# A change to a kernel

A Trainium2 kernel in raw Bass. Each change is traced through the code before it is run; then its result is given, and at the end why.

## The inputs

The reference program's inputs, by name, type and shape:

~~~text
x: float32 [8, 256, 128]
ctx_1024: float32 [8, 512, 128]
mask_SxS2_bk1: bool [256, 512]
L0_attn_Wq: float32 [128, 128]
L0_attn_bq: float32 [128]
L0_attn_Wk: float32 [128, 128]
L0_attn_bk: float32 [128]
L0_attn_Wv: float32 [128, 128]
L0_attn_bv: float32 [128]
L0_attn_Wo: float32 [128, 128]
L0_attn_bo: float32 [128]
L0_xattn_q_w: float32 [128, 128]
L0_xattn_q_b: float32 [128]
L0_xattn_k_w: float32 [128, 128]
L0_xattn_k_b: float32 [128]
L0_xattn_v_w: float32 [128, 128]
L0_xattn_v_b: float32 [128]
L0_xattn_o_w: float32 [128, 128]
L0_xattn_o_b: float32 [128]
L0_ffn_Wg: float32 [128, 8]
L0_ffn_bg: float32 [8]
L0_ffn_We: float32 [8, 128, 128]
L0_ffn_be: float32 [8, 128]
L1_attn_w_in: float32 [384, 128]
L1_attn_b_in: float32 [384]
L1_attn_w_out: float32 [128, 128]
L1_attn_b_out: float32 [128]
L1_xattn_Wq: float32 [128, 128]
L1_xattn_Wk: float32 [128, 128]
L1_xattn_Wv: float32 [128, 128]
L1_xattn_Wo: float32 [128, 128]
L1_xattn_lambda_param: float32 []
L1_xattn_ln1_g: float32 [128]
L1_xattn_ln1_b: float32 [128]
L1_xattn_ln2_g: float32 [128]
L1_xattn_ln2_b: float32 [128]
L1_xattn_ffn_w1: float32 [128, 512]
L1_xattn_ffn_b1: float32 [512]
L1_xattn_ffn_w2: float32 [512, 128]
L1_xattn_ffn_b2: float32 [128]
L1_ffn_w_up: float32 [512, 128]
L1_ffn_w_down: float32 [128, 512]
~~~

## The kernel

This version passes the check below. Parts that the changes do not touch are left out, as marked.

~~~python
from contextlib import ExitStack
from dataclasses import dataclass, field
import numpy as np
import concourse.bass as bass
from concourse import mybir
F32 = mybir.dt.float32
BF16 = mybir.dt.bfloat16
U8 = mybir.dt.uint8
ALU = mybir.AluOpType
ACT = mybir.ActivationFunctionType
AX = mybir.AxisListType
P = 128
B, S, D, SK = 8, 256, 128, 512
TQ, TK = S // P, SK // P
NE, FF = 8, 512
FC = FF // P
PARTS = 3
Q_OF = (0, 0, 0, 1, 2, 1)
K_OF = (1, 2, 0, 0, 0, 1)
NPROD = len(Q_OF)
NEG_MAX = -1.0e30
NEG_EXP = -3.0e38
LN_EPS, DEN_EPS, RMS_EPS = 1e-5, 1e-6, 1e-8
VW = 32
ZROWS = 2
HEADS = (16, 16, 16, 8)
HD = tuple(D // h for h in HEADS)
KEYS = (S, SK, S, SK)
GROUPS = tuple(h // 4 for h in HEADS)
# ... lines 30 to 36 stand in the diff
WIDE_ROWS = 64 + HALF_ROWS
LANES, SLOTS, WIDES, OUTS, OB, QN, MROWS = 3, 3, 2, 3, 1, 3, 4
CHAIN_OF = ("to0", "to1", "to2", "to3", "end")
PHASE_OF = {"to0": 0, "to1": 1, "to2": 2, "to3": 3}
ENGINES = ("pe", "act", "dve", "pool", "sp")
SEEN = 0.15
MAX_PE, MAX_DVE = (0, 0.23, 0.22, 0.23), (0, 0.68, 0.72, 0.62)
EXP_PE, EXP_BY, AV_PE = (0.3, 0.46, 0.36, 0.3), (0.62, 0.6, 0.5, 0.6), (1.2, 1.0, 0.8, 1.0)
NM_POOL, TURN_PE, TURN_DVE, KEEP_ACT = 1.2, 0.22, 0.28, 0.58
# ... lines 46 to 52 stand in the diff
    return [("dve", "stats" + n, 0.8, before), ("pool", "root" + n, 1.6, ("stats" + n,)), ("act", "rows" + n, 0.8, ("root" + n,)),
            ("pe", "turned" + n, 0.28, ("rows" + n,)), ("act", "turned kept" + n, 0.35, ("turned" + n,))]
def take_steps(p):
    norm = norm_steps("", () if p == 0 else ("updated",) if p != 2 else ("expert 3 kept",))
# ... lines 57 to 70 left out
    last = ("spread 0", "spread 1") if not early else ("k spread 0", "k spread 1", "q spread 0", "q spread 1")
    return steps + [("sp", "stack", 2.4, last)]
# ... lines 73 to 78 left out
for _i in range(4):
# ... lines 80 to 110 left out
class Run:
# ... lines 112 to 114 left out
    old: object = None
    new: object = None
    before: dict = field(default_factory=dict)
    last: object = None
    at: dict = field(default_factory=dict)
    spread: float = 0.0
@dataclass(eq=False)
class Event:
    kind: str
    core: object = None
    g: int = 0
    i: int = 0
# ... lines 127 to 133 stand in the diff
    never = 1e9
    free = {e: 0.0 for e in ENGINES}
    order = {e: [] for e in ENGINES}
    runs = []
    lane_free = [0.0] * LANES
    todo = [("to0", b, 0.0, None) for b in range(B)]
    slot_free, wide_free, out_free, query_free = [0.0] * SLOTS, [0.0] * WIDES, [0.0] * OUTS, [0.0] * QN
    query_of, query_before = {}, {}
    query_run = [None] * QN
    stacked, max_cores, exp_cores = [], [], []
# ... lines 144 to 147 left out
    exp_made, av_done, keep_done = [], [], []
    slot_users, wide_users, out_users = [[] for _ in range(SLOTS)], [[] for _ in range(WIDES)], [[] for _ in range(OUTS)]
    exp_queue, av_queue, keep_queue = [], [], []
    max_core = exp_core = None
    exp_next = 0
# ... lines 153 to 157 left out
    def chain_ready(run, step, t):
        _, name, _, needs = step
        last = run.last
# ... lines 161 to 181 left out
    while done < B:
        assert t < 3000, "the plan does not end"
        for l in range(LANES):
            if lane_free[l] <= t and (not by_lane[l] or FREES_LANE[by_lane[l][-1].name] in by_lane[l][-1].at):
                found = [c for c in todo if c[2] <= t]
                if found:
                    c = min(found, key=lambda c: c[1])
                    todo.remove(c)
                    name, b, _, old = c
# ... lines 191 to 200 left out
        if exp_core is None or exp_next == EXP_UNITS[exp_core.p] * GROUPS[exp_core.p]:
            found = [c for c in stacked if c not in exp_cores and (c.stacked if c.p == 0 else c.rows[0]) <= t]
            if found:
                exp_core = min(found, key=lambda c: (c.p > 0, max_cores.index(c) if c.p else c.b))
                exp_cores.append(exp_core)
                exp_next = 0
        for e in ENGINES:
# ... lines 208 to 219 left out
            if e == "pe":
                n = len(bank_used)
                bank = n < 2 or bank_used[n - 2] <= t
                if bank and turn_queue and turn_queue[0].core.nm[turn_queue[0].g] <= t:
                    found.append((RANK["turn"], 0, "turn", None, turn_queue[0]))
                elif bank and max_core and max_core.maxima < MAX_UNITS[max_core.p] * GROUPS[max_core.p]:
                    found.append((RANK["max"], 0, "max", None, None))
                u = len(exp_made)
                if exp_core and exp_next < EXP_UNITS[exp_core.p] * GROUPS[exp_core.p]:
                    g = exp_next // EXP_UNITS[exp_core.p]
                    if (u < 2 or exp_made[u - 2] <= t) and (exp_core.p == 0 or exp_core.rows[g] <= t):
# ... lines 231 to 238 stand in the diff
                if (x.core.p > 0) == (e == "act") and x.made <= t and (x.n < PROBS or (x.n - PROBS) // QUAD < len(av_done) and av_done[(x.n - PROBS) // QUAD] <= t):
                    found.append((RANK["exp"], 0, "exp", None, x))
            if e == "act" and keep_queue:
                k = keep_queue[0]
                if k.made <= t and (k.core.out >= 0 or min(out_free) <= t):
                    found.append((RANK["keep"], 0, "keep", None, k))
# ... lines 245 to 250 left out
            if e == "sp" and row_queue and row_queue[0].made <= t:
                found.append((RANK["row"], 0, "row", None, row_queue[0]))
# ... lines 253 to 255 left out
            if kind == "chain":
                _, name, us, _ = what
                at_step[e][run.lane] += 1
                order[e].append((t, Event(name, run=run)))
                end = t + us
# ... lines 261 to 307 left out
            elif kind == "max":
# ... lines 309 to 313 left out
                if ev.kind == "turn":
                    row = Event("row", ev.core, ev.g, 0, ev.n)
# ... lines 316 to 319 left out
            elif kind == "nm":
# ... lines 321 to 323 left out
                free[e] = t + NM_POOL
                ev.core.nm[ev.g] = t + NM_POOL + SEEN
            elif kind == "row":
                ev = row_queue.pop(0)
                order[e].append((t, ev))
                free[e] = t + ROW_SP * (1 if ev.core.p < 3 else 2)
                ev.core.rows[ev.g] = free[e] + ROW_LANDS
                row_landed.append(free[e] + ROW_LANDS)
            elif kind == "exp" and e == "pe":
                core, j, u = exp_core, exp_next, len(exp_made)
                ev = Event("exp", core, j // EXP_UNITS[core.p], j % EXP_UNITS[core.p], u)
                exp_next += 1
                exp_made.append(never)
                order[e].append((t, ev))
                free[e] = t + EXP_PE[core.p]
                ev.made = free[e] + SEEN
                exp_queue.append(ev)
                if exp_next == EXP_UNITS[core.p] * GROUPS[core.p] - EARLY:
                    todo.append((CHAIN_OF[core.p + 1], core.b, t, core))
# ... lines 343 to 352 stand in the diff
                order[e].append((t, ev))
                free[e] = t + EXP_BY[ev.core.p]
                exp_made[ev.n] = free[e] + SEEN
            elif kind == "av":
                ev = av_queue.pop(0)
                order[e].append((t, ev))
# ... lines 359 to 371 stand in the diff
                    ev.core.out = take(out_free)
                    out_users[ev.core.out].append(ev.core)
# ... lines 374 to 381 stand in the diff
        for run in lane:
            run.before = dict(seen)
            seen[run.name] += 1
    return order, runs, exp_cores, query_of, query_before, slot_users, wide_users, out_users
ORDER, RUNS, EXP_CORES, QUERY_OF, QUERY_BEFORE, SLOT_USERS, WIDE_USERS, OUT_USERS = plan()
MADE_BY, MADE = [], []
for _, _e in ORDER["pe"]:
# ... lines 389 to 400 stand in the diff
MROW_DMAS = (0, 2, 2, 4)
MROW_TO = [16 * sum(MROW_DMAS[e.core.p] for e in TURNS[n % MROWS:n + 1:MROWS]) for n in range(len(TURNS))]
STACK_DMAS = (4, 4, 4, 5)
SLOT_BEFORE, WIDE_BEFORE, OUT_BEFORE, STACK_TO = {}, {}, {}, {}
for _before, _users in ((SLOT_BEFORE, SLOT_USERS), (WIDE_BEFORE, WIDE_USERS), (OUT_BEFORE, OUT_USERS)):
    for _cores in _users:
        for _i, _c in enumerate(_cores):
            _before[_c] = _cores[_i - 1] if _i else None
for _cores in SLOT_USERS:
    for _i, _c in enumerate(_cores):
        STACK_TO[_c] = 16 * sum(STACK_DMAS[c.p] for c in _cores[:_i + 1])
OLD_RUN = {r.old: r for r in RUNS if r.old}
def run_before(run, names):
    run = run.last
    while run and run.name not in names:
        run = run.last
    return run
def counted(**per):
    return lambda run: sum(n * run.before[name] for name, n in per.items())
# ... lines 420 to 451 left out
def weave(lanes):
    at = [next(lane, None) for lane in lanes]
    while any(t is not None for t in at):
        i = min((t, i) for i, t in enumerate(at) if t is not None)[1]
        at[i] = next(lanes[i], None)
# ... lines 457 to 463 left out
        if e.run not in begun:
# ... lines 465 to 469 left out
def decoder(nc, x, ctxT, maskq, maskk, weights, columns, rows_in, experts_bias, out):
    with ExitStack() as ctx:
# ... lines 472 to 479 left out
        def sbs(n, name, shape, dt=F32):
            return [sb(f"{name}{i}", shape, dt) for i in range(n)]
# ... lines 482 to 485 left out
        ident = sb("ident", [P, P])
# ... lines 487 to 489 left out
        first = sb("first", [P, NE, NE])
# ... lines 491 to 495 left out
        keep = sb("keep", [P, 1])
# ... lines 497 to 500 left out
        X = sbs(B, "X", [P, TQ, D])
        QP = sbs(SLOTS, "QP", [P, 16, S], BF16)
        QW = sbs(WIDES, "QW", [P, 8, S], BF16)
        KS = sbs(SLOTS, "KS", [P, 8, SK], BF16)
        V = sbs(SLOTS, "V", [P, TK, 16, VW])
        KV = sbs(SLOTS, "KV", [P, 16, VW])
        qf = sbs(SLOTS, "qf", [P, P])
        mx = sbs(SLOTS, "mx", [P, TQ, 16])
# ... lines 509 to 515 stand in the diff
        scratch = sbs(LANES, "scratch", [P, PARTS * (S + SK)], BF16)
        hn = sbs(LANES, "hn", [P, TQ, D])
        hT = sbs(LANES, "hT", [P, S])
        An = sbs(LANES, "An", [P, TQ, D])
        stats = sbs(LANES, "stats", [P, TQ, 6])
        mv = sbs(LANES, "mv", [P, TQ, 2])
        rstd = sbs(LANES, "rstd", [P, TQ])
        nshift = sbs(LANES, "nshift", [P, TQ])
        rms = sbs(LANES, "rms", [P, TQ])
        ssum = sbs(LANES, "ssum", [P, TQ])
        rden = sbs(LANES, "rden", [P, TQ * 16])
        gl = sbs(LANES, "gl", [P, TQ, NE])
        gm = sbs(LANES, "gm", [P, TQ])
        gsum = sbs(LANES, "gsum", [P, TQ])
        grec = sbs(LANES, "grec", [P, TQ])
        gp = sbs(LANES, "gp", [P, TQ, NE])
        rank = sbs(LANES, "rank", [P, TQ, NE])
        gate = sbs(LANES, "gate", [P, TQ, NE])
# ... lines 534 to 546 left out
        bounce = [nc.dram_tensor(f"bounce{l}", (NPROD + ZROWS, P, S + SK), BF16, kind="Internal").ap() for l in range(LANES)]
        mb = psum("mb", [P, 2, 512])
        eb = psum("eb", [P, 2, 512])
        ob = psum("ob", [P, OB, 512])
        side = psum("side", [P, LANES, 512])
# ... lines 552 to 555 left out
        slot_init, values_init = sem("slot_init"), sem("values_init")
        dve_step, pool_step = sem("dve_step"), sem("pool_step")
        max_scores, max_used, nm_ready = sem("max_scores"), sem("max_used"), sem("nm_ready")
        exp_scores, av_done, out_kept = sem("exp_scores"), sem("av_done"), sem("out_kept")
# ... lines 560 to 569 left out
        an_ready, at_ready = sems(LANES, "an_ready", "at_ready")
        gexp_in, gexp_out, gate_ready, gateT_ready, experts_used = sems(LANES, "gexp_in", "gexp_out", "gate_ready", "gateT_ready", "experts_used")
        ffn_kept, acc_biased, sq_ready, rms_sum, rms_root = sems(LANES, "ffn_kept", "acc_biased", "sq_ready", "rms_sum", "rms_root")
        def w(name, lo=0, n=None):
            a, b = W_COLS[name]
            return W[:, a + lo:(a + lo + n) if n else b]
        def row(name):
            return rows[:, R_COLS[name][0]:R_COLS[name][1]]
        def c(name, i=0):
            return col[:, C_COLS[name] + i:C_COLS[name] + i + 1]
        def q_of(core, h, n=1):
            return QW[core.wide][0:WIDE_ROWS, h:h + n] if core.p == 3 else QP[core.slot][:, h:h + n]
# ... lines 582 to 588 stand in the diff
            old = SLOT_BEFORE[run.new]
            if old:
                eng.wait_ge(av_done, UNITS_TO[old])
        class Chain:
# ... lines 593 to 599 left out
            def link(self, ins, plain=False):
                self.done(ins)
                self.wait()
                if plain:
                    wait_alone(self.eng)
# ... lines 605 to 608 left out
        def _(sp):
# ... lines 610 to 616 left out
            sp.dma_start(rows[:], rows_in.to_broadcast([P, R_TOTAL])).then_inc(const_in, 16)
# ... lines 618 to 630 left out
            def spread(l, part, of, lo, n):
                at = [i for i in range(NPROD) if of[i] == part]
                every = at[1] - at[0] if len(at) > 1 else 1
                dst = bounce[l][at[0]:at[-1] + 1:every].rearrange("c p t -> p c t")[:, :, lo:lo + n]
                sp.dma_start(dst, parts[l][:, part, lo:lo + n].unsqueeze(1).to_broadcast([P, len(at), n])).then_inc(bounce_in[l], 16)
# ... lines 636 to 643 left out
            def chain_steps(run):
# ... lines 645 to 651 left out
                n, slot = KEYS[p], core.slot
                if p in (1, 3):
                    yield "ctx load"
                    last = run_before(run, ("to1", "to3"))
                    if last:
                        sp.wait_ge(lane_free[l], N_RUNS(last) + 1)
# ... lines 658 to 662 left out
                last = run_before(run, ("to0", "to1", "to2", "to3"))
                if last:
                    sp.wait_ge(stack_in[last.new.slot], STACK_TO[last.new])
# ... lines 666 to 681 left out
                sp.wait_ge(slot_init, slot + 1)
                slot_emptied(sp, run)
                if p == 3 and WIDE_BEFORE[core]:
                    sp.wait_ge(av_done, UNITS_TO[WIDE_BEFORE[core]])
                back = bounce[l].rearrange("c (d h) t -> (c d) h t", h=HEADS[p])
                for r in range(2):
                    if p == 3:
                        sp.dma_start(QW[core.wide][64 * r:64 * r + HALF_ROWS], back[HALF_ROWS * r:HALF_ROWS * (r + 1), :, 0:S]).then_inc(stack_in[slot], 16)
                        sp.dma_start(KS[slot][64 * r:64 * r + HALF_ROWS, :, 0:SK], back[HALF_ROWS * r:HALF_ROWS * (r + 1), :, S:S + n]).then_inc(stack_in[slot], 16)
                    else:
                        sp.dma_start(QP[slot][64 * r:64 * r + 64, r::2, :], back[0:64, r::2, 0:S]).then_inc(stack_in[slot], 16)
                        sp.dma_start(KS[slot][64 * r:64 * r + HALF_ROWS, :, 0:n], back[0:HALF_ROWS, r::2, S:S + n]).then_inc(stack_in[slot], 16)
                if p == 3:
                    sp.dma_start(QW[core.wide][HALF_ROWS:64], back[NPROD * 16:NPROD * 16 + 16, :, 0:S]).then_inc(stack_in[slot], 16)
            def row_of_maxima(e):
# ... lines 697 to 700 left out
                sp.wait_ge(stack_in[core.slot], STACK_TO[core])
                if core.p == 3:
                    for j in range(4):
                        at = HALF_ROWS + 2 * PARTS * (j % 2)
                        sp.dma_start(QW[core.wide][at:at + PARTS, 4 * g + j, :], row_[PARTS * j:PARTS * (j + 1), :]).then_inc(mrow_in[ring], 16)
                else:
                    for r in range(2):
                        at = 64 * r + HALF_ROWS
                        sp.dma_start(QP[core.slot][at:at + MAX_ROWS, 4 * g + r:4 * g + 4:2, :],
                                     row_[:].unsqueeze(1).to_broadcast([MAX_ROWS, 2, S])).then_inc(mrow_in[ring], 16)
# ... lines 711 to 713 left out
        def _(pool):
            chain = Chain(pool, pool_step)
            link, done = chain.link, chain.done
            G = nc.gpsimd
# ... lines 718 to 740 left out
            G.memset(ssum[0][:], 0.0).then_inc(pool_const, 2)
# ... lines 742 to 749 left out
            def shift(run):
                l = run.lane
                link(G.tensor_scalar(nshift[l][:], mv[l][:, :, 0], -1.0, None, ALU.mult))
                G.tensor_tensor(nshift[l][:], nshift[l][:], rstd[l][:], ALU.mult).then_inc(ln_shift[l], 1)
            def split_keys(run, n):
# ... lines 755 to 757 left out
                G.tensor_copy(parts[l][:, 1, S:S + n], xs[l][:, S:S + n]).then_inc(k_part[l], 1)
                pool.wait_ge(k_part[l], parts_before + 2)
                G.tensor_tensor(parts[l][:, 2, S:S + n], xs[l][:, S:S + n], parts[l][:, 1, S:S + n], ALU.subtract).then_inc(k_part[l], 1)
            def take(run, p, k):
# ... lines 762 to 765 left out
                if p == 0:
                    yield "qf"
                    pool.wait_ge(xs_ready[l], N_TO0(run) + 1)
                    G.tensor_copy(qf[run.new.slot][:], xs[l][:, P:2 * P]).then_inc(qf_ready[l], 1)
# ... lines 770 to 775 left out
            def bias(run, p):
# ... lines 777 to 781 left out
                G.tensor_tensor(X[b][:], X[b][:], row(f"o{p}").unsqueeze(1).to_broadcast([P, TQ, D]), ALU.add).then_inc(x_biased[b], 1)
            def chain_steps(run):
# ... lines 784 to 799 left out
                else:
                    yield "biased"
                    pool.wait_ge(x_updated[b], 4)
                    G.tensor_tensor(X[b][:], X[b][:], row("ln2_b").unsqueeze(1).to_broadcast([P, TQ, D]), ALU.add).then_inc(x_biased[b], 1)
# ... lines 804 to 807 left out
                    G.tensor_tensor(An[l][:], qn_of[b][:], row("ffn2").unsqueeze(1).to_broadcast([P, TQ, D]), ALU.add).then_inc(acc_biased[l], 1)
# ... lines 809 to 814 left out
                    link(G.tensor_tensor(rms[l][:], rms[l][:], constant[:, 3, :], ALU.add))
                    link(power(rms[l][:], rms[l][:], 2))
                    link(G.tensor_tensor(rstd[l][:], rms[l][:], rstd[l][:], ALU.mult))
# ... lines 818 to 821 left out
                    link(G.tensor_tensor(rms[l][:], rms[l][:], constant[:, 3, :], ALU.add))
                    power(rms[l][:], rms[l][:], 2).then_inc(rms_root[l], 1)
            def minus_maxima(e):
                slot, g = e.core.slot, e.g
                pool.wait_ge(max_used, e.n + 3)
                m = mx[slot][:, :, 4 * g:4 * g + 4]
                r = nmr[slot][:, :, 4 * g:4 * g + 4]
                n = [nm[slot][:, :, 4 * g:4 * g + 4, a] for a in range(PARTS)]
                done(G.tensor_scalar(n[0], m, -1.0, None, ALU.mult))
                link(G.tensor_scalar(r, m, -1.0, None, ALU.mult))
                link(G.tensor_tensor(r, r, n[0], ALU.subtract))
                link(G.tensor_copy(n[1], r))
                G.tensor_tensor(n[2], r, n[1], ALU.subtract).then_inc(nm_ready, 1)
            def values():
# ... lines 836 to 842 stand in the diff
            pe.wait_ge(pool_const, 2)
            def turn(run, k, src):
                l = run.lane
                pe.wait_ge(ln_rows[l], N_TURNS(run) + k)
                for t in range(TQ):
                    ins = nc.tensor.transpose(side[:, l, t * P:(t + 1) * P], src[:, t, :], ident[:])
                ins.then_inc(filled[l], 1)
            def take(run, p, k):
                l = run.lane
                bank = side[:, l, :]
                yield "turned"
                turn(run, k, qn_of[run.b] if p == 3 else hn[l])
# ... lines 855 to 863 left out
                for t in range(KEYS[p] // P):
                    ins = nc.tensor.matmul(bank[:, t * D:(t + 1) * D], src[:, t * P:(t + 1) * P], w(f"v{p}"), start=True, stop=True)
                ins.then_inc(filled[l], 1)
                if p == 0:
                    yield "keys"
                    pe.wait_ge(xs_ready[l], N_TO0(run) + 1)
                    nc.tensor.transpose(bank[:, 0:P], xs[l][:, S:S + P], ident[:]).then_inc(filled[l], 1)
                    yield "kv"
                    pe.wait_ge(kTM_ready[l], N_TO0(run) + 1)
                    nc.tensor.matmul(bank, kTM[l], V[run.new.slot][:, 0, :, :].rearrange("p h e -> p (h e)"), start=True, stop=True).then_inc(filled[l], 1)
# ... lines 874 to 890 stand in the diff
                for t in range(TQ):
                    ins = nc.tensor.transpose(bank[:, t * P:(t + 1) * P], An[l][:, t, :], ident[:])
                ins.then_inc(filled[l], 1)
                yield "projected"
                pe.wait_ge(at_ready[l], N_FINISH(run) + 1)
                for t in range(TQ):
                    ins = nc.tensor.matmul(bank[:, S + t * D:S + (t + 1) * D], AT[l][:, t * P:(t + 1) * P], w(f"o{p}"), start=True, stop=True)
                ins.then_inc(filled[l], 1)
            def experts(run):
                l, n = run.lane, N_TO2(run)
                bank = side[:, l, :]
                yield "turned 1"
                turn(run, 1, hn[l])
# ... lines 904 to 939 left out
            def chain_steps(run):
# ... lines 941 to 945 left out
                if name in ("to1", "to3"):
                    yield "ctx"
                    pe.wait_ge(ctx_in[l], 16 * (N_CTX(run) + 1))
                    nc.tensor.matmul(side[:, l, :], w(f"k{PHASE_OF[name]}"), cT[l][:], start=True, stop=True).then_inc(filled[l], 1)
# ... lines 950 to 984 left out
            def turn_maxima(e):
# ... lines 986 to 988 left out
                dst = mb[:, e.n % 2, :].bitcast(BF16)
# ... lines 990 to 993 left out
            def scores_for_maxima(e):
# ... lines 995 to 997 left out
                if g == 0 and i == 0:
                    pe.wait_ge(stack_in[core.slot], STACK_TO[core])
# ... lines 1000 to 1007 left out
            def scores(e):
                core, g, i, u = e.core, e.g, e.i, e.n
                p = core.p
                if g == 0 and i == 0:
                    pe.wait_ge(stack_in[core.slot], STACK_TO[core])
# ... lines 1013 to 1018 left out
                kt = i // 2
# ... lines 1020 to 1024 left out
                elif p == 2:
                    n = (S, P)[kt]
                    part = bank[:, 0:2 * n].rearrange("p (j q) -> p j q", j=2)
                    nc.tensor.matmul(part, identb[:], wink_add[:].rearrange("p a q -> p (a q)")[:, 0:n].unsqueeze(1).to_broadcast([P, 2, n]),
                                     start=True, stop=False, skip_group_check=True)
                    ins = nc.tensor.matmul(part, k_of(core, h, kt * P, P), q_of(core, h, 2)[:, :, S - n:S], start=False, stop=True, skip_group_check=True)
                elif p == 1:
                    part = bank.rearrange("p (j q) -> p j q", j=2)
                    nc.tensor.matmul(part, identb[:], maskk_add[:, kt:kt + 1, :].to_broadcast([P, 2, S]), start=True, stop=False, skip_group_check=True)
                    ins = nc.tensor.matmul(part, k_of(core, h, kt * P, P), q_of(core, h, 2), start=False, stop=True, skip_group_check=True)
                else:
                    for j in range(2):
                        ins = nc.tensor.matmul(bank[:, j * S:(j + 1) * S], k_of(core, h + j, kt * P, P), q_of(core, h + j)[:, 0, :], start=True, stop=True)
# ... lines 1038 to 1065 stand in the diff
                if e.g == 0:
                    pe.wait_ge(lane_free[core.run.lane], N_RUNS(core.run) + 1)
                pe.wait_ge(probs_by[MADE_BY[u + QUAD - 1]], MADE[u + QUAD - 1])
                for j in range(QUAD):
                    g, i = divmod(QUAD * e.g + j, EXP_UNITS[core.p])
# ... lines 1071 to 1077 left out
            program("pe", {"max": scores_for_maxima, "turn": turn_maxima, "exp": scores, "av": value_sums}, chain_steps, prelude())
        @block.scalar
        def _(act):
            act.wait_ge(const_in, 2 * 16)
            act.wait_ge(pool_const, 2)
            nc.scalar.activation(keep[:], row("lambda"), ACT.Exp, scale=1.0).then_inc(act_const, 1)
            def turned(run, what):
                l = run.lane
                act.wait_ge(filled[l], fill(run, what))
                nc.scalar.copy(hT[l][:], side[:, l, 0:S]).then_inc(hT_ready[l], 1)
# ... lines 1088 to 1096 left out
            def take(run, p, k):
# ... lines 1098 to 1100 left out
                if p == 3:
                    last = QUERY_BEFORE[run.b]
                    if last:
                        act.wait_ge(lane_free[last.lane], N_RUNS(last) + 1)
# ... lines 1105 to 1121 left out
                nc.scalar.copy(parts[l][:, 0, 0:S], xs[l][:, 0:S]).then_inc(q_part[l], 1)
                if KEYS[p] == S:
                    nc.scalar.copy(parts[l][:, 0, S:2 * S], xs[l][:, S:2 * S]).then_inc(k_part[l], 1)
                if p == 0:
                    yield "keys kept"
                    act.wait_ge(filled[l], fill(run, "keys"))
                    nc.scalar.copy(kTM[l], bank[:, 0:P]).then_inc(kTM_ready[l], 1)
            def ctx_keys(run, p):
# ... lines 1130 to 1132 left out
                nc.scalar.activation(xs[l][:, S:S + SK], side[:, l, :], ACT.Identity, bias=c("zero") if p == 3 else c(f"k{p}")).then_inc(ctx_kept[l], 1)
                act.wait_ge(ctx_kept[l], N_CTX(run) + 1)
                nc.scalar.copy(parts[l][:, 0, S:S + SK], xs[l][:, S:S + SK]).then_inc(k_part[l], 1)
            def finish(run):
# ... lines 1137 to 1139 left out
                nc.scalar.copy(AT[l][:], side[:, l, 0:S]).then_inc(at_ready[l], 1)
            def chain_steps(run):
# ... lines 1142 to 1150 left out
                elif name == "to2":
# ... lines 1152 to 1164 left out
                    nc.scalar.copy(xs[l][0:NE, S:2 * S], bank[0:NE, 0:S]).then_inc(gateT_ready[l], 1)
                    yield from take(run, 2, 2)
                else:
# ... lines 1168 to 1184 left out
                    nc.scalar.copy(xs[l][:, 0:2 * S], bank).then_inc(ffn_kept[l], 1)
# ... lines 1186 to 1193 left out
            def exponentials(e):
                core, u = e.core, e.n
                act.wait_ge(exp_scores, u + 1)
                if u >= PROBS:
                    act.wait_ge(av_done, u - PROBS + 1)
                n = 2 * P if core.p == 2 and e.i >= 2 else FF
# ... lines 1200 to 1211 stand in the diff
                for i in range(2):
                    ins = nc.scalar.activation(wtmp[:, i, :], w(("up", "down")[i]), ACT.Abs, accum_out=absum[:, i:i + 1])
                ins.then_inc(act_const, 1)
                yield 24
                act.wait_ge(ternary_ready, 1)
            program("act", {"exp": exponentials, "keep": keep_outputs}, chain_steps, prelude())
        @block.vector
        def _(dve):
# ... lines 1220 to 1222 left out
            def prelude():
                yield 0
                dve.wait_ge(pool_const, 2)
                for i in range(SLOTS):
                    V_.tensor_copy(KS[i][:], own_max[:].unsqueeze(2).to_broadcast([P, 8, SK]))
# ... lines 1228 to 1230 left out
                link(V_.tensor_scalar(maskq_add[:], maskq8, NEG_MAX, None, ALU.mult))
                link(V_.tensor_scalar(maskk_add[:], maskk8, NEG_EXP, None, ALU.mult))
                V_.tensor_reduce(own[:], head_of.rearrange("p a h -> p h a"), AX.X, ALU.add).then_inc(masks_ready, 1)
# ... lines 1234 to 1244 left out
                for i, n in enumerate(("up", "down")):
# ... lines 1246 to 1249 left out
                    link(V_.tensor_tensor(w(n), w(n), wtmp[:, i, :], ALU.add))
                V_.memset(junk[:, 0, 2:3], 0.0).then_inc(ternary_ready, 1)
                for i in range(OB):
                    V_.memset(junk[:, 0, 3 + i:4 + i], 0.0).then_inc(out_kept, 1)
# ... lines 1254 to 1266 left out
                dve.wait_ge(q_part[l], before + 2)
                V_.tensor_tensor(parts[l][:, 2, 0:S], xs[l][:, 0:S], parts[l][:, 1, 0:S], ALU.subtract).then_inc(q_part[l], 1)
            def values(run, p):
                l, slot, heads, hd, tk = run.lane, run.new.slot, HEADS[p], HD[p], KEYS[p] // P
# ... lines 1271 to 1284 stand in the diff
                l, b, slot = run.lane, run.b, run.new.slot
                yield "stats"
                if p == 0:
                    dve.wait_ge(x_in[b], 16)
                stats_of(run, X[b])
                if p == 0:
# ... lines 1291 to 1296 left out
                    V_.scalar_tensor_tensor(xs[l][:, 0:2 * S], f32_scratch[l][:, 0:2 * S], 1.0, xs[l][:, 0:2 * S], ALU.min, ALU.add).then_inc(xs_ready[l], 1)
# ... lines 1298 to 1303 left out
                    V_.tensor_tensor(KV[slot][:], side[:, l, :].rearrange("p (h e) -> p h e", h=16),
                                     own[:].unsqueeze(2).to_broadcast([P, 16, VW]), ALU.mult).then_inc(lane_free[l], 1)
# ... lines 1306 to 1308 left out
                    yield "values"
                    values(run, p)
            def finish(run, p):
                l, b, heads, hd = run.lane, run.b, HEADS[p], HD[p]
# ... lines 1313 to 1330 stand in the diff
                if p < 3:
                    dve.wait_ge(x_biased[b], p + 1)
                    V_.tensor_tensor(X[b][:], X[b][:], y, ALU.add).then_inc(x_updated[b], 1)
                    dve.wait_ge(x_updated[b], (1, 2, 4)[p])
                else:
                    link(V_.tensor_tensor(An[l][:], qn_of[b][:], y, ALU.add))
            def norm_affine(run, k, src, centred, g, dst, b_):
# ... lines 1338 to 1341 left out
                for t in range(TQ):
                    ins = V_.scalar_tensor_tensor(centred[:, t, :], src[:, t, :], mv[l][:, t, 0:1], row(g), ALU.subtract, ALU.mult)
# ... lines 1344 to 1346 left out
                for t in range(TQ):
                    ins = V_.scalar_tensor_tensor(dst[:, t, :], centred[:, t, :], rstd[l][:, t:t + 1], b_(t), ALU.mult, ALU.add)
                normed.append(ins)
            normed = []
            def experts(run):
# ... lines 1352 to 1383 left out
                V_.tensor_tensor(gate[l][:], gate[l][:], grec[l][:].unsqueeze(2).to_broadcast([P, TQ, NE]), ALU.mult).then_inc(gate_ready[l], 1)
                yield "gate bias kept"
                dve.wait_ge(filled[l], fill(run, "gate bias"))
                acc = An[l]
                V_.tensor_tensor(acc[:], X[b][:], bank[:, 0:S].rearrange("p (t d) -> p t d", t=TQ), ALU.add).then_inc(experts_used[l], 1)
                dve.wait_ge(experts_used[l], n * 4 + 1)
                dve.wait_ge(gate_ready[l], n + 1)
                for i in range(4):
# ... lines 1392 to 1394 left out
                    for e in range(4):
                        last = half_ == 1 and e == 3
# ... lines 1397 to 1405 left out
            def chain_steps(run):
# ... lines 1407 to 1418 left out
                else:
# ... lines 1420 to 1434 left out
                    V_.tensor_scalar(ssum[l][:], bank[:, S:S + TQ], 1.0 / FF, None, ALU.mult).then_inc(rms_sum[l], 1)
# ... lines 1436 to 1440 left out
            def maxima(e):
                core, g, i = e.core, e.g, e.i
                slot = core.slot
# ... lines 1444 to 1464 left out
            def masked_products(e):
                u = e.n
                dve.wait_ge(exp_scores, u + 1)
                if u >= PROBS:
                    dve.wait_ge(av_done, u - PROBS + 1)
                V_.tensor_tensor(probs[:, u % PROBS, :].rearrange("p (j q) -> p j q", j=4), eb[:, u % 2, :].rearrange("p (j q) -> p j q", j=4),
                                 tri[:].unsqueeze(1).to_broadcast([P, 4, P]), ALU.mult).then_inc(probs_by[0], 1)
# ... lines 1472 to 1527 left out
~~~

## The check

Each version is built for the chip and then run in the instruction-level simulator with its race detector on. The run must end, and the outputs must be finite and agree with the reference within bounds. A version can fail by a data race, a semaphore race, a deadlock, NaN or inf, wrong values, a read of memory that it has not written, or a refusal by the build. The simulator fills memory that was never written with NaN and refuses most reads of bytes that still belong to an earlier tile.

## Change 1, to the kernel above

~~~diff
--- before.py
+++ after.py
@@ -30,7 +30,7 @@
 SCALE = (1.0, 8 ** -0.5, 8 ** -0.5, 16 ** -0.5)
 MAX_UNITS = (0, 8, 4, 8)
 EXP_UNITS = (2, 8, 4, 8)
-V_AT = (8, 8, 8, 0)
+V_AT = ((8, 17), (8, 17), (8, 17), (0,))
 PROBS, QUAD, AHEAD = 8, 4, 2
 MAX_ROWS = 4 * PARTS
 HALF_ROWS = NPROD * 8
@@ -46,7 +46,7 @@
 ROW_SP, ROW_LANDS, STACK_LANDS, SPREAD_LANDS, CTX_LANDS = 0.6, 2.2, 7.0, 3.0, 3.5
 EARLY, X_LANDS = 8, 9.0
 def finish_steps(p):
-    return [("pe", "outputs", (1.8, 1.8, 1.8, 1.0)[p], ()), ("pool", "biased", 0.75, ()),
+    return [("pe", "outputs", 0.65, ()), ("pool", "biased", 0.75, ()),
             ("dve", "scaled", 0.95, ("outputs",)), ("pe", "scaled turned", 0.28, ("scaled",)), ("act", "scaled kept", 0.3, ("scaled turned",)),
             ("pe", "projected", 0.5, ("scaled kept",)), ("dve", "updated", 0.45, ("projected", "biased"))]
 def norm_steps(n, before):
@@ -127,7 +127,7 @@
     n: int = 0
     run: object = None
     made: float = 0.0
-    pair: int = 0
+    turn: int = 0
     first: bool = False
     last: bool = False
 def plan():
@@ -231,8 +231,7 @@
                         found.append((RANK["exp"], 0, "exp", None, None))
                 if av_queue:
                     a = av_queue[0]
-                    pair = a.pair
-                    if exp_made[QUAD * a.n + QUAD - 1] <= t and (not a.first or pair < OB or (pair - OB < len(keep_done) and keep_done[pair - OB] <= t)):
+                    if exp_made[QUAD * a.n + QUAD - 1] <= t and (not a.first or a.turn < OB or (a.turn - OB < len(keep_done) and keep_done[a.turn - OB] <= t)):
                         found.append((RANK["av"], 0, "av", None, a))
             if e in ("act", "dve") and exp_queue:
                 x = exp_queue[0]
@@ -343,10 +342,9 @@
                 elif EXP_UNITS[core.p] * GROUPS[core.p] <= EARLY and exp_next == 1:
                     todo.append((CHAIN_OF[core.p + 1], core.b, t, core))
                 if u % QUAD == QUAD - 1:
-                    per = 2 * EXP_UNITS[core.p] // QUAD
                     a = Event("av", core, j // QUAD, 0, u // QUAD)
-                    a.first, a.last = a.g % per == 0, a.g % per == per - 1
-                    a.pair = sum(GROUPS[c.p] // 2 for c in exp_cores[:-1]) + a.g // per
+                    a.first, a.last = j == QUAD - 1, exp_next == EXP_UNITS[core.p] * GROUPS[core.p]
+                    a.turn = len(exp_cores) - 1
                     av_queue.append(a)
             elif kind == "exp":
                 ev = exp_queue.pop(0)
@@ -359,13 +357,12 @@
                 free[e] = t + AV_PE[ev.core.p]
                 av_done.append(free[e] + SEEN)
                 if ev.last:
-                    k = Event("keep", ev.core, ev.g // (2 * EXP_UNITS[ev.core.p] // QUAD), 0, ev.pair)
+                    k = Event("keep", ev.core, 0, 0, ev.turn)
                     k.made = free[e] + SEEN
                     keep_queue.append(k)
-                    if k.g == GROUPS[ev.core.p] // 2 - 1:
-                        slot_free[ev.core.slot] = free[e] + SEEN
-                        if ev.core.wide >= 0:
-                            wide_free[ev.core.wide] = free[e] + SEEN
+                    slot_free[ev.core.slot] = free[e] + SEEN
+                    if ev.core.wide >= 0:
+                        wide_free[ev.core.wide] = free[e] + SEEN
             elif kind == "keep":
                 ev = keep_queue.pop(0)
                 if ev.core.out < 0:
@@ -374,8 +371,7 @@
                 order[e].append((t, ev))
                 free[e] = t + KEEP_ACT
                 keep_done.append(free[e] + SEEN)
-                if ev.g == GROUPS[ev.core.p] // 2 - 1:
-                    ev.core.kept = free[e] + SEEN
+                ev.core.kept = free[e] + SEEN
         t += 0.05
     for lane in by_lane:
         seen = {n: 0 for n in CHAIN_OF}
@@ -389,12 +385,11 @@
     if _e.kind == "exp":
         MADE_BY.append(int(_e.core.p > 0))
         MADE.append(sum(b == MADE_BY[-1] for b in MADE_BY))
-UNITS_TO, PAIRS_TO = {}, {}
-_u = _pairs = 0
-for _c in EXP_CORES:
+UNITS_TO, PHASES_TO = {}, {}
+_u = 0
+for _i, _c in enumerate(EXP_CORES):
     _u += EXP_UNITS[_c.p] * GROUPS[_c.p]
-    _pairs += GROUPS[_c.p] // 2
-    UNITS_TO[_c], PAIRS_TO[_c] = _u, _pairs
+    UNITS_TO[_c], PHASES_TO[_c] = _u, _i + 1
 TURNS = [e for _, e in ORDER["pe"] if e.kind == "turn"]
 TURN_N = {(e.core, e.g): i for i, e in enumerate(TURNS)}
 NM_N = {(e.core, e.g): i for i, e in enumerate([e for _, e in ORDER["pool"] if e.kind == "nm"])}
@@ -509,7 +504,7 @@
         nmr = sbs(SLOTS, "nmr", [P, TQ, 16])
         nm = sbs(SLOTS, "nm", [P, TQ, 16, PARTS], BF16)
         mrow = sbs(MROWS, "mrow", [MAX_ROWS, S], BF16)
-        OT = sbs(OUTS, "OT", [P, 4, S])
+        OT = sbs(OUTS, "OT", [P, 2, S])
         qn = sbs(QN, "qn", [P, TQ, D])
         cT = sbs(LANES, "cT", [P, SK])
         xs = sbs(LANES, "xs", [P, FC * S])
@@ -582,7 +577,7 @@
         def k_of(core, h, lo, n):
             return KS[core.slot][0:WIDE_ROWS, h, lo:lo + n] if core.p == 3 else KS[core.slot][:, h // 2, lo:lo + n]
         def v_of(core, t, h):
-            return V[core.slot][:].rearrange("p t h e -> p (t h) e")[:, t * HEADS[core.p] + h, :]
+            return V[core.slot][:, t, h, :]
         def wait_alone(eng):
             eng.nop(nofuse=True)
         def slot_emptied(eng, run):
@@ -836,7 +831,9 @@
                 for i in range(SLOTS):
                     yield 0.5 + 5 * i
                     link(G.memset(V[i][:], 0.0))
-                    G.memset(V[i][:, :, :, 16:17], 1.0).then_inc(values_init, 1)
+                    for j, at in enumerate(V_AT[0]):
+                        ins = G.memset(V[i][:, :, 8 * j:8 * j + 8, at + 8:at + 9], 1.0)
+                    ins.then_inc(values_init, 1)
             program("pool", {"nm": minus_maxima}, chain_steps, values())
         @block.tensor
         def _(pe):
@@ -874,17 +871,13 @@
             def finish(run, p):
                 l, o = run.lane, run.old.out
                 bank = side[:, l, :]
-                n, heads = HD[p] + 1, HEADS[p]
                 yield "outputs"
-                pe.wait_ge(out_kept, OB + PAIRS_TO[run.old])
+                pe.wait_ge(out_kept, OB + PHASES_TO[run.old])
                 if run.name in ("to1", "to3"):
                     pe.wait_ge(ctx_kept[l], N_CTX(run) + 1)
-                chosen = ident[:].rearrange("p (h e) -> p h e", e=VW)[:, :, V_AT[p]:V_AT[p] + n]
                 for t in range(TQ):
-                    for g in range(GROUPS[p]):
-                        lo = (t * heads + 4 * g) * n
-                        ins = nc.tensor.matmul(bank[:, lo:lo + 4 * n].rearrange("p (h e) -> p h e", e=n), OT[o][:, g, t * P:(t + 1) * P], chosen,
-                                               start=True, stop=True)
+                    for half in range(2):
+                        ins = nc.tensor.transpose(bank[:, (2 * t + half) * P:(2 * t + half + 1) * P], OT[o][:, half, t * P:(t + 1) * P], ident[:])
                 ins.then_inc(filled[l], 1)
                 yield "scaled turned"
                 pe.wait_ge(an_ready[l], N_FINISH(run) + 1)
@@ -1038,28 +1031,29 @@
                 ins.then_inc(exp_scores, 1)
             def values(core, g, i, u):
                 p = core.p
-                pair = PAIRS_TO[core] - GROUPS[p] // 2 + g // 2
-                bank = ob[:, pair % OB, (g % 2) * S:(g % 2 + 1) * S]
+                turn_ = PHASES_TO[core] - 1
+                bank = ob[:, turn_ % OB, (g % 2) * S:(g % 2 + 1) * S]
+                begin, end = g < 2, g >= GROUPS[p] - 2
                 pr = probs[:, u % PROBS, :]
                 kt = i // 2
                 heads = (2 * (i % 2), 2 * (i % 2) + 1)
-                if g % 2 == 0 and i == 0:
-                    pe.wait_ge(out_kept, pair + 1)
+                if g == 0 and i == 0:
+                    pe.wait_ge(out_kept, turn_ + 1)
                 if p == 0:
                     for t in range(TQ):
                         for j in heads:
                             at = ((j % 2) * TQ + t) * P
                             nc.tensor.matmul(bank[32 * j:32 * j + 32, t * P:(t + 1) * P], v_of(core, t, 4 * g + j), pr[:, at:at + P],
-                                             start=True, stop=(t == 0), skip_group_check=True)
+                                             start=begin, stop=(end and t == 0), skip_group_check=True)
                     for j in heads:
                         ins = nc.tensor.matmul(bank[32 * j:32 * j + 32, P:2 * P], KV[core.slot][:, 4 * g + j, :], qf[core.slot][:],
-                                               start=False, stop=True, skip_group_check=True)
+                                               start=False, stop=end, skip_group_check=True)
                 else:
                     n = (S, P)[kt] if p == 2 else S
                     last = 1 if p == 2 else TK - 1
                     for j in heads:
                         ins = nc.tensor.matmul(bank[32 * j:32 * j + 32, S - n:S], v_of(core, kt, 4 * g + j), pr[:, (j % 2) * n:(j % 2 + 1) * n],
-                                               start=(kt == 0), stop=(kt == last), skip_group_check=True)
+                                               start=(begin and kt == 0), stop=(end and kt == last), skip_group_check=True)
                 ins.then_inc(av_done, 1)
             def value_sums(e):
                 core, u = e.core, QUAD * e.n
@@ -1200,12 +1194,11 @@
                 nc.scalar.activation(probs[:, u % PROBS, 0:n], eb[:, u % 2, 0:n], ACT.Exp, scale=SCALE[core.p]).then_inc(probs_by[1], 1)
             def keep_outputs(e):
                 core = e.core
-                units = UNITS_TO[core] - (GROUPS[core.p] // 2 - 1 - e.g) * 2 * EXP_UNITS[core.p]
-                act.wait_ge(av_done, units)
+                act.wait_ge(av_done, UNITS_TO[core])
                 last = OLD_RUN[OUT_BEFORE[core]] if OUT_BEFORE[core] else None
                 if last:
                     act.wait_ge(filled[last.lane], fill(last, "outputs"))
-                nc.scalar.copy(OT[core.out][:, 2 * e.g:2 * e.g + 2, :].rearrange("p g q -> p (g q)"), ob[:, e.n % OB, :]).then_inc(out_kept, 1)
+                nc.scalar.copy(OT[core.out][:].rearrange("p g q -> p (g q)"), ob[:, e.n % OB, :]).then_inc(out_kept, 1)
             def prelude():
                 yield 18.0
                 act.wait_ge(w_in[3], 16)
@@ -1271,14 +1264,15 @@
                 dve.wait_ge(filled[l], fill(run, "v"))
                 dve.wait_ge(values_init, slot + 1)
                 slot_emptied(dve, run)
-                vb = side[:, l, 0:tk * D].rearrange("p (m d) -> p m d", d=hd)
-                dst = V[slot][:].rearrange("p t h e -> p (t h) e")[:, 0:tk * heads, V_AT[p]:V_AT[p] + hd]
-                if p == 3:
-                    ins = V_.tensor_copy(dst, vb)
-                else:
-                    bias = row(f"v{p}").rearrange("p (h d) -> p h d", d=hd)
-                    for t in range(tk):
-                        ins = V_.tensor_tensor(dst[:, t * heads:(t + 1) * heads, :], vb[:, t * heads:(t + 1) * heads, :], bias, ALU.add)
+                vb = side[:, l, 0:tk * D].rearrange("p (t h d) -> p t h d", t=tk, d=hd)
+                for j, at in enumerate(V_AT[p]):
+                    h = slice(8 * j, 8 * j + 8)
+                    dst = V[slot][:, 0:tk, h, at:at + hd]
+                    if p == 3:
+                        ins = V_.tensor_copy(dst, vb)
+                    else:
+                        bias = row(f"v{p}").rearrange("p (h d) -> p h d", d=hd)[:, h, :]
+                        ins = V_.tensor_tensor(dst, vb[:, :, h, :], bias.unsqueeze(1).to_broadcast([P, tk, 8, hd]), ALU.add)
                 if p:
                     ins.then_inc(lane_free[l], 1)
             def take(run, p, k):
@@ -1313,18 +1307,24 @@
                 n = N_FINISH(run)
                 yield "scaled"
                 dve.wait_ge(filled[l], fill(run, "outputs"))
-                m = TQ * heads
-                o = side[:, l, 0:m * (hd + 1)].rearrange("p (m e) -> p m e", e=hd + 1)
-                r = rden[l][:, 0:m]
+                n = TQ * 8
+                o = side[:, l, :].rearrange("p (n e) -> p n e", e=VW)
+                a = An[l][:].rearrange("p t (h d) -> p t h d", d=hd)
+                r = rden[l][:].rearrange("p (j n) -> p j n", n=n)
+                for j, at in enumerate(V_AT[p]):
+                    if p == 0:
+                        ins = V_.tensor_scalar(r[:, j, :], o[:, :, at + hd], DEN_EPS, None, ALU.add)
+                    else:
+                        ins = V_.reciprocal(r[:, j, :], o[:, :, at + hd])
+                link(ins)
                 if p == 0:
-                    link(V_.tensor_scalar(r, o[:, :, hd], DEN_EPS, None, ALU.add))
                     link(V_.reciprocal(r, r))
-                else:
-                    link(V_.reciprocal(r, o[:, :, hd]))
-                if p == 3:
-                    link(V_.tensor_scalar(r, r, keep[:], None, ALU.mult))
-                V_.tensor_tensor(An[l][:].rearrange("p t (h d) -> p (t h) d", d=hd), o[:, :, 0:hd],
-                                 r.unsqueeze(2).to_broadcast([P, m, hd]), ALU.mult).then_inc(an_ready[l], 1)
+                elif p == 3:
+                    link(V_.tensor_scalar(r[:, 0, :], r[:, 0, :], keep[:], None, ALU.mult))
+                for j, at in enumerate(V_AT[p]):
+                    ins = V_.tensor_tensor(a[:, :, 8 * j:8 * j + 8, :], o[:, :, at:at + hd].rearrange("p (t h) d -> p t h d", t=TQ),
+                                           r[:, j, :].rearrange("p (t h) -> p t h", t=TQ).unsqueeze(3).to_broadcast([P, TQ, 8, hd]), ALU.mult)
+                ins.then_inc(an_ready[l], 1)
                 yield "updated"
                 dve.wait_ge(filled[l], fill(run, "projected"))
                 y = side[:, l, S:2 * S].rearrange("p (t d) -> p t d", t=TQ)
~~~

### Trace

1. Hunks in order.
- `V_AT` becomes a tuple of column starts per phase: (8, 17) for p 0 to 2, (0,) for p 3.
- `finish_steps`: the planned cost of "outputs".
- `Event.pair` becomes `turn`. The plan's `av` condition, `first`/`last`, `keep` event, slot and wide release now count one turn per core.
- `PAIRS_TO` becomes `PHASES_TO`.
- `OT` shrinks from [P, 4, S] to [P, 2, S].
- `v_of` indexes `V[core.slot][:, t, h, :]`.
- Pool puts the ones at column 16 for heads 0-7 and column 25 for heads 8-15.
- PE `finish` makes four fp32 transposes filling the `side` bank.
- PE `values` writes `ob` with `start` only for g < 2 and `stop` only for the last two groups; its `out_kept` wait is once per core.
- ACT `keep_outputs` copies the bank once per core.
- DVE `values` writes `V` per half of the heads.
- DVE `finish` reads 32-wide blocks, computes `rden` and writes `An` per half.

2. V layout. For p < 3, head h in 0-7 has values in columns 8..15 and a one in 16; head h in 8-15 has values in 17..24 and a one in 25. All else is zero from `link(G.memset(V[i][:], 0.0))`. Do stale bytes matter when p 3 used the slot earlier? It writes columns 0..15 of heads 0-7. A later p < 3 core rewrites 8..15 and leaves 0..7 stale. Those yield output rows 32j+0..7, while the readers take `at:at+hd` and `at + hd`, which are 8..16 and 17..25. Heads 8-15 are never written by p 3. For p 3 itself the one at column 16 of heads 0-7 still stands. The layout closes: two heads can share a 32-row block, provided the PE really adds them.

3. Output indexing. Group g writes block j of half g % 2 with head 4g+j. Half 0 thus receives heads 0-3 (g=0) and 8-11 (g=2); half 1 receives 4-7 and 12-15. After transpose, column (2t+half)·128 + 32j + e is n = 8t + 4·half + j, so n = 8t + (h mod 8). `p (t h) d` with t=TQ matches. 16·32 = 512 columns fill one `side` bank exactly; `rden` has 32 = 2·16 entries. For p 3 the single j=0 pass covers 8 heads of width 16. This closes.

4. Operands and chaining. The DVE patterns have at most three free dims, and each takes at most one tensor input from PSUM, with `row(...)` or `rden` in SBUF. Transposes read SBUF `OT` and `ident`, and write PSUM. `link(ins)` follows the last of two reciprocals. Does it cover the first? The Trainium skill's VectorE page describes the queue as strict FIFO and says the next op waits for the pipe to empty, so the later op's semaphore stands after the earlier op. The bodies of `done` and `wait`, which `link` calls, are left out; the printed use fits.

5. Semaphores for `ob`. OB = 1, so the prelude raises `out_kept` to 1. Core 0: turn_=0, PE waits for 1; ACT waits `av_done >= UNITS_TO[core]`, copies, and raises it to 2. Core 1: PE waits for 2. Core k waits for k+1, met by the keep of core k-1. `finish` waits for OB + PHASES_TO = 1 + (k+1), met by core k's own keep. `OT` reuse waits on `filled` for the previous user's "outputs". `filled` is still raised once per "outputs". In the plan, p 0 has 8 exp units, so av events at j=3 (first) and j=7 (last); p 1 has 32 units, 8 av events. No cycle is seen.

6. `side` bank. "outputs" now writes all 512 columns. The context keys there are waited for by `ctx_kept`. "scaled turned" rewrites columns 0:256 only after `an_ready`, attached to the last DVE read of the bank. "projected" writes 256:512 after `at_ready`, which follows. This closes.

7. Accumulation in `ob`. Both halves lie in one bank: 512 fp32 = 2 KiB, half 0 in columns 0:256 and half 1 in 256:512. Does the sum started by g=0 survive until g=2? Take p 1, heads j=0,1, quadrants 0 and 1, n=256.
- g=0, kt=0: `start=(begin and kt == 0)` is True on 0:256. Bits of 0:256 set. kt=1..3 add.
- g=1, kt=0: `begin` is True, so start=True on 256:512 of the same quadrants. The Trainium skill's PSUM page says such a matmul clears the written bits of the whole 2 KiB bank on the quadrants written, not merely its own columns. Data of 0:256 stays, its bits are now clear.
- g=2, kt=0: `begin` is False, start=False on 0:256. The bit is clear, so the product overwrites g=0's sum and sets the bit. kt=1..3 add to that.
- g=3, kt=0: start=False on 256:512, bits still set from g=1, so it adds correctly.

The same happens in quadrants 2 and 3 through i % 2 = 1. Before the change this was harmless: g=0 was finished when g=1 started, and nothing was added to its columns later.

8. Phase 0 under the same rule. In g=0, t=0 starts 0:128, then t=1 starts 128:256 and clears the first. g=1 clears both of those, and its own t=1 clears 256:384. g=2 overwrites 0:128 and 128:256 (then `KV` adds to the latter); g=3 overwrites 256:384 and adds on 384:512. Heads 0-3 are lost for all queries, and heads 4-7 for the first 128.

9. What do the lost heads hold? Row 16 of half 0 now comes from column 16 of heads 8-11, which is zero, as are columns 8..15. In phase 0, `V_.tensor_scalar(..., DEN_EPS, None, ALU.add)` gives 1e-6, the reciprocal is 1e6, and times zero gives 0: finite and wrong, flowing into `X`. In phase 1, `V_.reciprocal(r[:, j, :], o[:, :, at + hd])` has no epsilon and its input is exactly 0 for heads 0-3. It yields inf, and the following multiply forms 0·inf = NaN in `An`. The projection spreads NaN into every column of `X`.

10. Could a group check refuse it? Every matmul in `values` has `skip_group_check=True`, so no refusal shows. Could it be a race? All writers are PE in program order, with the ACT read ordered by `av_done`. Phase 3 has GROUPS 2, so both groups begin and end by themselves and are unharmed.

11. Weighing: synchronisation, shapes and layout hold on the printed lines. The bit clearing by g=1 is certain on every schedule. Wrong finite values arise in phase 0 but do not stop the run. The first non-finite value arises in phase 1's reciprocal and reaches the outputs, so the forecast is NaN or inf, with plain wrong values as the next most likely report.

Verdict before the run: it produces NaN or inf (chance of passing: 6 in 100).

### Result

The version produced NaN or inf.

~~~text
NonfiniteError: rden0 has 8192 nonfinite elements, 50%
~~~

## Trying a fix

Steps 7 and 9 found it. The `rden0` operand is `r[:, 0, :]` broadcast over 8 columns: 128·16·8 = 16384 elements. The infinities of heads 0-3 make 8192, or 50%. Only the first matmul per quadrant of the turn may start; bits left clear let half 1 overwrite.

~~~diff
--- before.py
+++ after.py
@@ -1034,5 +1034,5 @@
                 turn_ = PHASES_TO[core] - 1
                 bank = ob[:, turn_ % OB, (g % 2) * S:(g % 2 + 1) * S]
-                begin, end = g < 2, g >= GROUPS[p] - 2
+                begin, end = g == 0, g >= GROUPS[p] - 2
                 pr = probs[:, u % PROBS, :]
                 kt = i // 2
@@ -1045,5 +1045,5 @@
                             at = ((j % 2) * TQ + t) * P
                             nc.tensor.matmul(bank[32 * j:32 * j + 32, t * P:(t + 1) * P], v_of(core, t, 4 * g + j), pr[:, at:at + P],
-                                             start=begin, stop=(end and t == 0), skip_group_check=True)
+                                             start=(begin and t == 0), stop=(end and t == 0), skip_group_check=True)
                     for j in heads:
                         ins = nc.tensor.matmul(bank[32 * j:32 * j + 32, P:2 * P], KV[core.slot][:, 4 * g + j, :], qf[core.slot][:],
~~~

Each quadrant now gets one start per turn, at g=0 with t=0 or kt=0. It clears the bank's bits there; the first write to every other column overwrites, and later groups add to it. Phase 3 keeps its sums too, since g=1 finds clear bits. No count or space changes. The remaining risk is a layout or bound fault that the infinities hid; the traced indexing closes, so a pass is likely. Chance of passing: 88 in 100.

The patched version passed the check.

The pass confirms the cause and, in the simulator, the arithmetic; the patched version was not run on a chip. The patch cures the fault and gives up nothing of the change. The cause's "Only the first matmul per quadrant of the turn may start" is too strict: in phase 3 a start at g=1 harms nothing, since g=0's sum is complete. No run tested phase 0's `t == 0` alone.

## Why change 1 failed

The deciding rule is from the Trainium skill's PSUM page: a starting matmul clears the written bits of the whole 2 KiB bank on the quadrants it writes, and leaves the data. The old kernel started each group too, but the columns of one start were finished before the next start in the same quadrant, and nothing of that turn was added to them afterwards. By that page a chip loses the same sums; the failing version was not run on one.

The trace in hindsight. The forecast of NaN or inf was right. Step 7 decided it, with step 8 for phase 0 and step 9 for the zero denominator; their ranges recount correctly. The run stopped at `rden0`, so it does not show the spread through `An` and `X` that step 9 describes.

Step 4 is false in its source, "VectorE page describes the queue as strict FIFO": that wording stands on the TensorE and PSUM pages. The VectorE page calls the DRAIN "not a data-visibility fence", a warning that the step left out. The patched version keeps that chaining, so the simulator accepts it. Step 4 also rested on left-out lines: the printed `link` calls `done` and `wait`, whose bodies are not shown.

The loss named in step 8 is absent from the patched version, where neither group 1 nor t=1 starts any more.

To carry over. When a change makes several matmul groups add into a PSUM bank that they share by columns, list every start per bank and quadrant, and check that none falls between two writes that must add up.
